# A change to a kernel

A Trainium2 kernel in raw Bass. Each change is traced through the code before it is run; then its result is given, and at the end why.

## The inputs

From the reference program:

~~~python
kernel_name = 'mk_prb_d1_jaxref_r8_c63ea5'
~~~

The reference program's inputs, by name, type and shape:

~~~text
L0_attn_x: float32 [4, 1024, 128]
L0_attn_W_attn: float32 [128, 384]
L0_attn_b_attn: float32 [384]
L0_attn_W_proj: float32 [128, 128]
L0_attn_b_proj: float32 [128]
L0_attn_score_gain: float32 []
L0_ffn_gate_w: float32 [128, 8]
L0_ffn_gate_b: float32 [8]
L0_ffn_w1: float32 [8, 128, 256]
L0_ffn_b1: float32 [8, 256]
L0_ffn_w2: float32 [8, 128, 256]
L0_ffn_b2: float32 [8, 256]
L0_ffn_wg: float32 [8, 256, 256]
L0_ffn_bg: float32 [8, 256]
L0_ffn_w3: float32 [8, 256, 128]
L0_ffn_b3: float32 [8, 128]
~~~

## The kernel

This version passes the check below. Parts that the changes do not touch are left out, as marked.

~~~python
from contextlib import ExitStack
import concourse.bass as bass
from concourse import mybir
F32 = mybir.dt.float32
BF16 = mybir.dt.bfloat16
I32 = mybir.dt.int32
ALU = mybir.AluOpType
ACT = mybir.ActivationFunctionType
AX = mybir.AxisListType.X
P = 128
LN_EPS = 1e-5
SMALL = 1e-6
HUGE = 1e30
TINY = 1e-37
HALF = 512
TERMS = ((0, 3, 0), (3, 5, 1), (5, 6, 2))
NK = 6
VW = 10
SUM_R, SUM_U = 8, 9
def wait(engine, semaphore, value):
    if isinstance(value, int) and value <= 0:
        return
    engine.wait_ge(semaphore, value)
def layer_kernel(nc, x, w_attn, b_attn, w_proj, b_proj, score_gain, gate_w, gate_b,
                 w1, b1, w2, b2, wg, bg, w3, b3, out):
    B, T, C = x.shape
    E, _, F = w1.shape
    H = 16
    D = C // H
    N = B * T
    NT = N // P
    TB = T // P
    assert C == P and D == 8 and F == 2 * P
    TOPK = 2
    NX = -(-(N * TOPK + E * (P - 1)) // P)
    NX += -NX % 4
    XW = C + 2
    NQ = B * H // 4
    CH = T // HALF
    STEPS = [(c, j) for c in range(CH) for j in range(TB) if P * j < HALF * (c + 1)]
    NS = len(STEPS)
    NH = 2 * NS
    LOW = [max(0, P * j - HALF * c) for c, j in STEPS]
    DIAG = [P * j >= HALF * c for c, j in STEPS]
    ND = 2 * sum(DIAG)
    masks_to = lambda y: y // NH * ND + sum(DIAG[z // 2] for z in range(y % NH + 1))
    PIECES, MCOLS = [], TB - 1
# ... lines 48 to 63 left out
    NP = len(PIECES)
    ENDS = [max(k for k in range(NS) if STEPS[k][0] == c) for c in range(CH)]
    LAST = [2 * max(k for k in range(NS) if STEPS[k][0] == c) + 1 for c in range(CH)]
    PLAN = ["V", "VA", "V", "VA", "V", "VA", "VA", "VA", "", "V", "", "", "V", "", "", "",
            "V", "VA", "V", "VA", "V", "VA", "VA", "VA"]
    PIECE_OF = [(h, e) for h in range(NH) for e in PLAN[h]]
    assert len(PIECE_OF) == NP
    R_POOL = {1, 3, 5, 7, 8, 10, 12, 14, 17, 19, 21, 23}
    RLAG, AVLAG = 2, 5
    NU, NW = 8, 8
    NSLOT, NPB = 5, 2
    QUAD_SLOTS = -(-4 * NS // NSLOT) * NSLOT
    slot_of = lambda n: n % (4 * NS) % NSLOT
    def slot_free(n):
        q, k = divmod(n, 4 * NS)
        v = q * QUAD_SLOTS + k - NSLOT
        return v // QUAD_SLOTS * 4 * NS + min(v % QUAD_SLOTS + 1, 4 * NS)
    def pieces_done(m, engine):
        q, k = divmod(m, NP)
        return q * sum(e == engine for _, e in PIECE_OF) + sum(e == engine for _, e in PIECE_OF[:k + 1])
    NE = B - 1
    MID = NQ // 2 - 1
    def by_pool(i, y):
        if isinstance(i, int) and (i == 0 and y < POOL_FROM or i > 0 and y < 0):
            return False
        return y % NH in R_POOL
    POOL_FROM = 2 * NH - 8
    DRAIN = ((0, 1), (2, 3), (4, 5))
    ROUTE_M, ROUTE_PLACES, ROUTE_STEPS = 13, 30, 33
    ctx = ExitStack()
    with ctx:
        def sb(name, shape, dt=F32):
            return ctx.enter_context(nc.sbuf_tensor(name, shape, dt))
        def sem(name):
            return ctx.enter_context(nc.semaphore(name))
        def dram(name, shape, dt=F32):
            return nc.dram_tensor(name, shape, dt, kind="Internal").ap()
# ... lines 101 to 127 left out
        xn = xn_row[:, :, 0:C]
# ... lines 129 to 135 left out
        gate_v, gate_p = sb("gate_v", [P, 1]), sb("gate_p", [P, NX])
        msum = sb("msum", [P, NQ, 4, MCOLS])
        weights = ExitStack()
        w12, wgs, w3s, b12, bgs, b3s = [weights.enter_context(nc.sbuf_tensor(name, shape, F32)) for name, shape in (
            ("w12", [P, E, 2 * F]), ("wgs", [P, E, 2, F]), ("w3s", [P, E, 2, C]),
            ("b12", [P, E, 2 * F]), ("bgs", [P, E, F]), ("b3s", [P, E, C]))]
        weights.close()
        xr = xn
        x_t, xnT_all = [weights.enter_context(nc.sbuf_tensor(name, shape, F32)) for name, shape in (
            ("x_t", [P, NT, C]), ("xnT_all", [P, B, T]))]
        qkf = x_t[:, :, :].rearrange("p n c -> p (n c)").rearrange("p (a s t) -> p a s t", a=2, s=2)
        xnb = [weights.enter_context(nc.sbuf_tensor(f"xnb{i}", [P, TB, C], F32)) for i in range(2)]
        xnT = [weights.enter_context(nc.sbuf_tensor(f"xnT{i}", [P, T], F32)) for i in range(2)]
        vb = [weights.enter_context(nc.sbuf_tensor(f"vb{i}", [P, 4, TB, 4, VW], F32)) for i in range(2)]
        rest = weights.enter_context(nc.sbuf_tensor("rest", [P, 2, T], F32))
        weights.close()
        gat = sb("gat", [P, 2, NT, C])
        mrow_l, sums_l, fw_l = sb("mrow_l", [P, 1, H, TB]), sb("sums_l", [P, 2, 1, P]), sb("fw_l", [P, 3, P])
        yT_l = sb("yT_l", [P, T])
        sb("rest_of_weights", [P, E * (7 * F + 3 * C) - 2 * NT * C - T - 6 * P])
        xt = [xt4[:, i, :] for i in range(4)]
        bank = [ctx.enter_context(nc.psum_tensor(f"bank{i}", [P, 2, HALF], F32)) for i in range(4)]
        c_pool, c_vec = sem("constants_pool"), sem("constants_vec")
        w_in, w_ffn = sem("small_weights_in"), sem("ffn_weights_in")
        x_in, w_late = sem("x_in"), sem("late_weights_in")
        s_gain = sem("gain_sign")
        ln_v, ln_s = sem("ln_vector"), sem("ln_sqrt")
        xnb_ready, tr_done, xnT_ready = sem("xnb_ready"), sem("xn_transposed"), sem("xnT_ready")
        xnT_kept = sem("xnT_kept")
        q_mm, k_mm, v_mm, g_mm = sem("q_mm"), sem("k_mm"), sem("v_mm"), sem("gate_mm")
        qk_f = sem("qk_float_ready")
        v_ev, lg_ev, k_mean, m_mm = sem("v_evacuated"), sem("logits_evacuated"), sem("k_mean"), sem("k_mean_mm")
        part_a, part_v, part_p = sem("part_rounded"), sem("part_rest"), sem("last_part_rounded")
        part_out = [sem(f"parts_stored{b}") for b in range(B)]
        v_out = [sem("v_stored0"), sem("v_stored1")]
        route, r_mm, r_exp = sem("route"), sem("route_mm"), sem("route_exp")
        z_out, row_end, xs_out = sem("xs_emptied"), sem("row_ends"), sem("xs_scattered")
        qk_in = [sem("quad_in0"), sem("quad_in1")]
        s_ready, u_ready, w_done, w_mask = sem("scores_ready"), sem("u_ready"), sem("w_done"), sem("w_masked")
        r_ready = [sem(f"r_ready{i}") for i in range(NW)]
        r_used, u_used = sem("r_used"), sem("u_used")
        acc_ev = sem("acc_evacuated")
        y_out, s_out = [sem("y_stored0"), sem("y_stored1")], [sem("sums_stored0"), sem("sums_stored1")]
# ... lines 179 to 181 left out
        f = {n: sem("ffn_" + n) for n in
             ("tx", "cx", "mx", "bx", "z", "tz", "cz", "mg", "bg", "sl", "ts", "cs", "my", "by", "wy")}
        rows_in = sem("row_info_in")
        m_row = sem("piece_sums_by_row")
# ... lines 186 to 189 left out
        B_POOL = 2
# ... lines 191 to 194 left out
        def tmp(name, shape, dt=F32):
            return phase.enter_context(nc.sbuf_tensor(name, shape, dt))
        st = tmp("st", [P, TB, 6])
        mvb = tmp("mvb", [P, TB, 2])
        mv = tmp("mv", [P, NT, 2])
        lnw = tmp("lnw", [P, 5, NT])
# ... lines 201 to 209 left out
        phase.enter_context(nc.sbuf_tensor("before_parts", [P, (NU + NW) * 2 * HALF - (B - 1) * 3 * T], F32))
        parts = tmp("parts", [P, B, 2, 3, T], BF16)
        phase.close()
        U = [tmp(f"U{i}", [P, 2, HALF]) for i in range(NU)]
        W = [tmp(f"W{i}", [P, 2, HALF]) for i in range(NW)]
# ... lines 215 to 218 left out
        QS = [tmp(f"QS{i}", [P, 2, T], BF16) for i in range(2)]
        KS = [tmp(f"KS{i}", [P, 4, T], BF16) for i in range(2)]
        VS = [tmp(f"VS{i}", [P, TB, 4, VW]) for i in range(2)]
# ... lines 222 to 235 left out
        x_v = x.rearrange("b (t p) c -> p (b t) c", p=P)
# ... lines 237 to 242 left out
        def rows_of(ap, n):
            return ap.to_broadcast([P, n])
        score = lambda n: bank[slot_of(n) // 2][:, slot_of(n) % 2, :]
        piece = lambda m: bank[2 + m % NPB][:, 1, :]
        def piece_sums(engine, bs, to, quads):
            for e in "VA":
                engine.wait_ge(p_used[e], pieces_done(NP * quads - 1, e))
            by_n = msum[:, :, :, :].rearrange("p (b q) g n -> p n b (q g)", b=B)
            for n in range(TB):
                if n == TB - 1:
                    engine.memset(to[:, :, :, n], 0.0).then_inc(m_row, 1)
                elif TB - 1 + n < MCOLS:
                    engine.tensor_tensor(to[:, :, :, n], by_n[:, n, bs, :], by_n[:, TB - 1 + n, bs, :], ALU.add).then_inc(m_row, 1)
                else:
                    engine.tensor_copy(to[:, :, :, n], by_n[:, n, bs, :]).then_inc(m_row, 1)
        def rest_of(engine, b):
            for n in range(2):
                for s in (1, 0):
                    engine.wait_ge(part_a, 4 * b + 2 * n + 2 - s)
                    if n == 0:
                        wait(engine, part_p, 2 * b - s)
                    else:
                        engine.wait_ge(part_v, 4 * b + 2 - s)
                    engine.tensor_tensor(rest[:, s, :], rest[:, s, :] if n else qkf[:, b % 2, s, :],
                                         parts[:, b, s, n, :], ALU.subtract).then_inc(part_v, 1)
        def experts(engine, t):
            at = 4 * (t - 1) if not isinstance(t, int) or t else 0
            return nc.values_load_multi_w_load_instructions(
                te[0:1, at:at + 8] if isinstance(at, int) else te[0:1, bass.ds(at, 8)], engines=[engine],
                min_val=0, max_val=E - 1, skip_runtime_bounds_check_because="te is a minimum with E - 1")[1]
        block = ctx.enter_context(nc.Block())
        @block.sync
        def _(sp):
            for b in range(B):
                wait(sp, x_in, 16 * b)
                sp.dma_start(x_t[:, b * TB:(b + 1) * TB, :], x_v[:, b * TB:(b + 1) * TB, :]).then_inc(x_in, 16)
            sp.wait_ge(c_pool, 13)
            empty_rows = xs_d.rearrange("(k four p) c -> p k four c", four=4, p=P)
            for k in range(4):
                sp.dma_start(empty_rows[:, :, k, :], xt4[:, k:k + 1, :].to_broadcast([P, NX // 4, XW])).then_inc(z_out, 16)
            with sp.Fori(0, B // 2) as i:
                for par in range(2):
                    sp.wait_ge(v_ev, i * 2 + par + 3)
                    for hq in range(4):
                        sp.dma_start(v_d[i * 8 + par * 4 + hq].rearrange("p t n -> p (t n)"),
                                     vb[par][:, hq].rearrange("p t g n -> p (t g n)")).then_inc(v_out[par], 16)
            def load_quad(q, par):
                for r in range(2):
                    rows = slice(64 * r, 64 * r + NK * D)
                    sp.dma_start(QS[par][rows, :, :], qk_q[0, q, r]).then_inc(qk_in[par], 16)
                    sp.dma_start(KS[par][rows, r::2, :], qk_q[1, q, r]).then_inc(qk_in[par], 16)
                sp.dma_start(VS[par][:, :, :, :].rearrange("p t g n -> p t (g n)"), v_d[q]).then_inc(qk_in[par], 16)
            def store_quad(q, i, par):
                sp.wait_ge(acc_ev, (q + 1) * CH)
                for k, at in enumerate((SUM_R, SUM_U)):
                    sp.dma_start(s_q[q, k], yq[par][at::32, :, :].rearrange("g c n -> g (c n)")).then_inc(s_out[par], 16)
                for g in range(4):
                    sp.dma_start(y_d[q * 4 + g], yq[par][32 * g:32 * g + D, :, :].rearrange("p c n -> p (c n)"),
                                 ).then_inc(y_out[par], 16)
            for b in range(B):
                for s in (1, 0):
                    sp.wait_ge(part_p, 2 * b + 2 - s)
                    for k, to, part in TERMS:
                        some = parts[:, b, 1, 0:to - k, :] if s else \
                            parts[:, b, 0, part:part + 1, :].to_broadcast([P, to - k, T])
                        sp.dma_start(qk_d[s, b * P:(b + 1) * P, k:to, :], some).then_inc(part_out[b], 16)
                if b == 1:
                    for par in range(2):
                        sp.wait_ge(v_out[par], 64 * (B // 2) + 1)
                    sp.wait_ge(part_out[0], 96)
                    sp.wait_ge(c_vec, 10)
                    load_quad(0, 0)
            load_quad(1, 1)
            for b in range(B):
                sp.wait_ge(part_out[b], 96)
            for to, w in ((w12[:, :, 0:F], w1), (w12[:, :, F:2 * F], w2)):
                sp.dma_start(to, w.rearrange("e c n -> c e n")).then_inc(w_ffn, 16)
            for e in range(E):
                sp.dma_start(wgs[:, e, :, :], wg[e].rearrange("(k p) n -> p k n", p=P)).then_inc(w_ffn, 16)
                sp.dma_start(w3s[:, e, :, :], w3[e].rearrange("(k p) n -> p k n", p=P)).then_inc(w_ffn, 16)
            for to, v, n in ((b12[:, :, 0:F], b1, F), (b12[:, :, F:2 * F], b2, F), (bgs[:, :, :], bg, F), (b3s[:, :, :], b3, C)):
                sp.dma_start(to, v.rearrange("(a e) n -> a e n", a=1).to_broadcast([P, E, n])).then_inc(w_ffn, 16)
            def next_quad(i, par):
                store_quad(i * 2 + par, i, par)
                sp.wait_ge(u_used, i * (2 * NH) + (par + 1) * NH)
                load_quad(i * 2 + (par + 2), par)
            with sp.Fori(0, MID - 1) as i:
                for par in range(2):
                    next_quad(i, par)
# ... lines 332 to 335 left out
            def ffn_sp(i, k):
                wait(sp, f["tx"], i - 3)
                sp.dma_start(xt[k][:, :], xs_t[i]).then_inc(fx[k], 16)
            for i in range(8):
                ffn_sp(i, i % 4)
            def load_y(b):
                sp.dma_start(yT[b][:, :], y_d[b * H:(b + 1) * H].rearrange("h d t -> (h d) t")).then_inc(y_in[b], 16)
            def ffn_tiles_sp(lo, hi):
                with sp.Fori(lo, hi) as t:
                    for k in range(4):
                        ffn_sp(t * 4 + k, k)
# ... lines 347 to 354 left out
            ffn_tiles_sp(2, 3)
            sp.dma_start(xr[:, :, :], x_v).then_inc(x_again, 16)
            ffn_tiles_sp(3, 4)
            for b in range(NE):
# ... lines 359 to 394 left out
            def store(lo, hi):
                sp.dma_start(out_v[:, lo:hi, :], xr[:, lo:hi, :]).then_inc(res_out, 16)
# ... lines 397 to 406 left out
        def _(pool):
            pool.memset(ident[:, :], 0.0).then_inc(c_pool, 1)
            pool.memset(tri[:, :], 0.0).then_inc(c_pool, 1)
            pool.memset(ones[:, :], 1.0).then_inc(c_pool, 1)
            pool.memset(sel[:, :, :], 0.0).then_inc(c_pool, 1)
            pool.memset(xt4[:, :, :], 0.0).then_inc(c_pool, 1)
            pool.wait_ge(c_pool, 5)
            pool.iota(xt4[:, :, C], [[P, 4]], base=N * TOPK, channel_multiplier=1,
                      allow_small_or_imprecise_dtypes=True).then_inc(c_pool, 1)
            pool.affine_select(out=ident[:, :], in_=ident[:, :], compare_op=ALU.not_equal, fill=1.0, base=0,
                               pattern=[[-1, P]], channel_multiplier=1).then_inc(c_pool, 1)
            pool.affine_select(out=tri[:, :], in_=ones[:, :], compare_op=ALU.is_gt, fill=0.0, base=0,
                               pattern=[[1, P]], channel_multiplier=-1).then_inc(c_pool, 1)
            pool.affine_select(out=causal[:, :], in_=ones[:, :], compare_op=ALU.is_ge, fill=0.0, base=0,
                               pattern=[[1, P]], channel_multiplier=-1).then_inc(c_pool, 1)
            pool.affine_select(out=sel[:, :, :].rearrange("p a (m d) -> p a m d", d=D),
                               in_=sel[:, :, :].rearrange("p a (m d) -> p a m d", d=D), compare_op=ALU.not_equal, fill=1.0,
                               base=0, pattern=[[-1, TB], [-TB, H], [0, D]], channel_multiplier=1).then_inc(c_pool, 1)
            pool.iota(iota8[:, :], [[1, E]], base=-E, channel_multiplier=0,
                      allow_small_or_imprecise_dtypes=True).then_inc(c_pool, 1)
            pool.iota(iota_t[:, :], [[P, NT]], base=0, channel_multiplier=0,
                      allow_small_or_imprecise_dtypes=True).then_inc(c_pool, 1)
            pool.iota(iota_x[:, :], [[1, NX + 4]], base=-1, channel_multiplier=0,
                      allow_small_or_imprecise_dtypes=True).then_inc(c_pool, 1)
            pool.wait_ge(c_pool, 13)
            rest_of(pool, 0)
            pool.wait_ge(z_out, 16 * 4)
            pool.wait_ge(route, ROUTE_STEPS)
            for k in range(TOPK):
                wait(pool, xs_out, 16 * k * NT)
                pool.iota(xn_row[:, :, C], [[P, NT]], base=k * N, channel_multiplier=1,
                          allow_small_or_imprecise_dtypes=True).then_inc(row_end, 1)
                pool.tensor_copy(xn_row[:, :, C + 1], prob[:, :, k]).then_inc(row_end, 1)
                pool.wait_ge(row_end, 2 * k + 2)
                for t in range(NT):
                    pool.indirect_dma_start(xs_d, bass.IndirectOffsetOnAxis(pos[:, k, t:t + 1], 0),
                                            xn_row[:, t, :], None).then_inc(xs_out, 16)
            def attention_pool(i, first, drain, start=0):
                for x in range(start, 2 * NH):
                    if not drain and DIAG[x % NH // 2]:
                        pool.wait_ge(w_done, i * (4 * NH) + 2 * (x + 1))
                        pool.tensor_tensor(W[x % NW][:, :, 0:P], W[x % NW][:, :, 0:P],
                                           causal[:, :].unsqueeze(1).to_broadcast([P, 2, P]),
                                           ALU.mult).then_inc(w_mask, 1)
                    y = x - 1
                    if (y < start and first) or (y >= 0 and drain) or not by_pool(i, y):
                        continue
                    w = HALF - LOW[y % NH // 2]
# ... lines 455 to 458 left out
                    pool.tensor_tensor(W[y % NW][:, :, 0:w], W[y % NW][:, :, 0:w], W[y % NW][:, :, 0:w],
                                       ALU.mult).then_inc(r_ready[y % NW], 1)
            pool.wait_ge(w_mask, masks_to(POOL_FROM - 1))
            attention_pool(0, True, False, POOL_FROM)
# ... lines 463 to 467 left out
            def x_and_bias(b):
                pool.wait_ge(x_again, 16)
                pool.wait_ge(w_late, 48)
                some = xr[:, b * TB:(b + 1) * TB, :]
                pool.tensor_tensor(some, some, bp[:, :].unsqueeze(1).to_broadcast([P, TB, C]), ALU.add).then_inc(res_x, 1)
            def times_scale(b):
                pool.wait_ge(y_in[b], 16)
                pool.wait_ge(sc_in[b], 16)
                pool.tensor_tensor(yT[b][:, :], yT[b][:, :], scale[b][:, :], ALU.mult).then_inc(yn_ready, 1)
            beside = [(4 + 2 * b, x_and_bias, b) for b in range(NE)] + [(10 + 2 * b, times_scale, b) for b in range(NE)]
            beside.append((16, x_and_bias, B - 1))
            done = 0
            for until, work, b in beside + [(NX // 4, None, 0)]:
                with pool.Fori(done, until) as t:
                    for k in range(4):
                        pool.wait_ge(f["wy"], (t * 4 + k + 1) * 2)
                        pool.tensor_tensor(gate_p[:, bass.ds(t * 4 + k, 1)], ones[:, 0:1], ones[:, 0:1], ALU.mult)
                        pool.indirect_dma_start(ys_d, bass.IndirectOffsetOnAxis(row_to[k][:, :], 0),
                                                yb[k][:, :], None).then_inc(fy[k], 16)
                if work:
                    work(b)
# ... lines 489 to 492 left out
            for b in range(B_POOL):
                tiles = slice(b * TB, (b + 1) * TB)
                pool.wait_ge(gathered[b], 16 * TOPK)
                for k in range(TOPK):
                    wait(pool, res_p, b * TOPK + k)
                    pool.tensor_tensor(xr[:, tiles, :], xr[:, tiles, :], gat[:, k, tiles, :], ALU.add).then_inc(res_p, 1)
        @block.scalar
        def _(act):
            act.dma_start(wa[:, :], w_attn).then_inc(w_in, 16)
            act.dma_start(gain[:, :], rows_of(score_gain, 1)).then_inc(w_in, 16)
            act.dma_start(bq[:, :], b_attn[0:C].rearrange("(p a) -> p a", a=1)).then_inc(w_in, 16)
            act.dma_start(bv[:, :], rows_of(row(b_attn[2 * C:3 * C]), C)).then_inc(w_in, 16)
            act.dma_start(wgate[:, :], gate_w).then_inc(w_in, 16)
            act.dma_start(bgate[:, :], rows_of(row(gate_b), E)).then_inc(w_late, 16)
            act.dma_start(wp[:, :], w_proj).then_inc(w_late, 16)
            act.dma_start(bp[:, :], rows_of(row(b_proj), C)).then_inc(w_late, 16)
            act.wait_ge(ln_v, 3 * B + 1)
            act.activation(lnw[:, 1, :], lnw[:, 0, :], ACT.Sqrt).then_inc(ln_s, 1)
            act.wait_ge(w_in, 16 * 5)
            act.activation(gsign[:, 0:1], gain[:, :], ACT.Sign).then_inc(s_gain, 1)
            act.activation(gsign[:, 1:2], gain[:, :], ACT.Abs).then_inc(s_gain, 1)
            act.wait_ge(s_gain, 1)
            act.activation(bq_s[:, :], bq[:, :], ACT.Copy, scale=gsign[:, 0:1]).then_inc(s_gain, 1)
            act.wait_ge(s_gain, 3)
            with act.Fori(0, B // 2) as i:
                for par in range(2):
                    act.wait_ge(ln_v, i * 2 + (3 * B + 8 + par))
                    act.copy(xnb[par][:, :, :], xn[:, bass.ds(i * 2 * TB + par * TB, TB), :]).then_inc(xnb_ready, 1)
                for par in range(2):
                    act.wait_ge(tr_done, i * 2 + par + 1)
                    act.activation(xnT[par][:, :], flat[par], ACT.Identity,
                                   accum_out=ksum[:, bass.ds(i * 2 + par, 1)]).then_inc(xnT_ready, 1)
                for par in range(2):
                    act.wait_ge(g_mm, i * 2 + par + 1)
                    act.copy(logit[:, bass.ds(i * 2 * TB + par * TB, TB), :].rearrange("p t e -> p (t e)"),
                             bank[par][:, 0, 0:TB * E]).then_inc(lg_ev, 1)
                for par in range(2):
                    act.wait_ge(xnT_ready, i * 2 + par + 1)
                    act.copy(xnT_all[:, bass.ds(i * 2 + par, 1), :].rearrange("p a t -> p (a t)"),
                             xnT[par][:, :]).then_inc(xnT_kept, 1)
            part_of = lambda b, s, n: parts[:, bass.ds(b, 1), s, n, :].rearrange("p a t -> p (a t)")
            with act.Fori(0, B // 2) as i:
                for par in range(2):
                    act.wait_ge(m_mm, i * 2 + par + 1)
                    act.activation(k_off[:, par:par + 1], bank[2][:, 0, 0:1], ACT.Copy, scale=-1.0 / T).then_inc(k_mean, 1)
# ... lines 538 to 552 left out
            for b in range(B - 1):
                act.wait_ge(part_out[b], 96)
            def attention_act(i, first, drain, xs=range(2 * NH)):
                for x in xs:
                    par, h = divmod(x, NH)
                    if not drain:
                        w = HALF - LOW[h // 2]
                        wait(act, u_used, i * (2 * NH) + (x - NU + 1))
                        for r in range(2):
                            act.wait_ge(s_ready, i * (4 * NH) + (2 * x + r + 1))
# ... lines 563 to 592 left out
            def msum_at(q, g, col):
                return msum[:, q, g, col:col + 1] if isinstance(q, int) else msum[:, bass.ds(q, 1), g, col]
# ... lines 595 to 597 left out
            def ffn_act(i, par, lo, hi):
                o = 1 - par
                if lo >= 0 and hi > 0:
                    act.wait_ge(f["tx"], i + 1)
                    wait(act, f["mx"], i - 1)
                    act.copy(xT[par][:, :], bank[0][:, 0, 0:P]).then_inc(f["cx"], 1)
                if lo >= 2 and hi > -2:
                    act.wait_ge(f["tz"], i - 1)
                    wait(act, f["mg"], i - 3)
                    act.copy(zT[par][:, :, :].rearrange("p a n -> p (a n)"), bank[1][:, 0, 0:F]).then_inc(f["cz"], 1)
                if lo >= 3 and hi > -3:
                    act.wait_ge(f["bg"], i - 2)
                    wait(act, f["ts"], i - 4)
                    act.activation(sg[o][:, :], gb[o][:, :], ACT.Silu).then_inc(f["sl"], 1)
                if lo >= 4 and hi > -4:
                    act.wait_ge(f["ts"], i - 3)
                    wait(act, f["my"], i - 5)
                    act.copy(sT[par][:, :, :].rearrange("p a n -> p (a n)"), bank[2][:, 0, 0:F]).then_inc(f["cs"], 1)
            for i in range(8):
# ... lines 617 to 628 left out
        def _(pe):
            pe.wait_ge(c_pool, 13)
            pe.wait_ge(w_in, 16 * 5)
            with pe.Fori(0, B // 2) as i:
# ... lines 633 to 649 left out
            def k_and_q(b):
                pe.wait_ge(xnT_kept, b + 1)
                for s, done in ((1, k_mm), (0, q_mm)):
                    pe.wait_ge(qk_f, b * 2 + 2 - s)
                    if s == 1:
                        pe.matmul(bank[2][:, 0, 0:1], wa[:, C:2 * C], ksum[:, bass.ds(b, 1)],
                                  start=True, stop=True).then_inc(m_mm, 1)
                    for c in range(CH):
                        last = pe.matmul(bank[1 - s][:, c, :], wa[:, s * C:(s + 1) * C],
                                         xnT_all[:, bass.ds(b, 1), c * HALF:(c + 1) * HALF].rearrange("p a t -> p (a t)"),
                                         start=True, stop=True)
                    last.then_inc(done, 1)
# ... lines 662 to 668 left out
            with pe.Fori(1, B) as b:
                k_and_q(b)
            def attention_pe(i, first, drain, xs=range(2 * NH)):
                for x in xs:
                    par, h = divmod(x, NH)
                    if not drain:
# ... lines 675 to 678 left out
                        for r in range(2):
                            wait(pe, w_done, i * (4 * NH) + slot_free(2 * x + r))
                            pe.matmul(score(2 * x + r)[:, 0:HALF - lo], KS[par][:, 2 * p + r, P * j:P * (j + 1)],
                                      QS[par][:, p, HALF * c + lo:HALF * (c + 1)], start=True, stop=True).then_inc(s_ready, 1)
                    for m, (at_h, e) in enumerate(PIECE_OF):
                        if not drain and at_h == h:
                            before = PIECE_OF[m - NPB][1]
                            wait(pe, p_used[before], i * pieces_done(2 * NP - 1, before)
                                 + pieces_done(par * NP + m - NPB, before))
                            at = 0
# ... lines 689 to 700 left out
                    if has_r:
                        if STEPS[y % NH // 2][1] == 0 and y % 2 == 0:
                            wait(pe, acc_ev, i * (2 * CH) + (y // NH * CH + STEPS[y % NH // 2][0]))
                        average(y, W[y % NW], False).then_inc(r_used, 1)
                        if y % NH in LAST:
                            average(y, U[y % NU], True).then_inc(u_used, 1)
            def average(y, src, of_u):
                c, j = STEPS[y % NH // 2]
                lo = LOW[y % NH // 2]
                for r in range(2):
                    g = y % 2 * 2 + r
                    last = pe.matmul(bank[3][32 * g:32 * g + VW, 0, lo:HALF],
                                     usel[:, :] if of_u else VS[y // NH % 2][:, j, g, :], src[:, r, 0:HALF - lo],
                                     start=(j == 0 and not of_u), stop=(y % NH // 2 in ENDS and of_u),
                                     skip_group_check=True)
                return last
# ... lines 717 to 725 left out
            def ffn_pe(i, t, k, lo, hi, expert):
                par, o = k % 2, 1 - k % 2
                if hi > 0:
                    pe.wait_ge(fx[k], (t + 1) * 16)
                    wait(pe, f["cx"], i)
                    pe.transpose(bank[0][:, 0, 0:P], xt[k][:, 0:C], ident[:, :]).then_inc(f["tx"], 1)
                if lo >= 1 and hi > -1:
                    e = expert(1)
                    pe.wait_ge(f["cx"], i)
                    wait(pe, f["bx"], i - 1)
                    pe.matmul(bank[0][:, 1, :], xT[o][:, :], w12[:, bass.ds(e, 1), :].rearrange("p a n -> p (a n)"),
                              start=True, stop=True).then_inc(f["mx"], 1)
                if lo >= 2 and hi > -2:
                    pe.wait_ge(f["z"], i - 1)
                    wait(pe, f["cz"], i - 2)
                    for h in range(2):
                        last = pe.transpose(bank[1][:, 0, h * P:(h + 1) * P], zb[par][:, h * P:(h + 1) * P], ident[:, :])
                    last.then_inc(f["tz"], 1)
                if lo >= 3 and hi > -3:
                    e = expert(3)
                    pe.wait_ge(f["cz"], i - 2)
                    wait(pe, f["bg"], i - 3)
                    for h in range(2):
                        last = pe.matmul(bank[1][:, 1, 0:F], zT[o][:, h, :],
# ... lines 750 to 752 left out
                if lo >= 4 and hi > -4:
                    pe.wait_ge(f["sl"], i - 3)
                    wait(pe, f["cs"], i - 4)
                    for h in range(2):
                        last = pe.transpose(bank[2][:, 0, h * P:(h + 1) * P], sg[par][:, h * P:(h + 1) * P], ident[:, :])
                    last.then_inc(f["ts"], 1)
                if lo >= 5:
                    e = expert(5)
                    pe.wait_ge(f["cs"], i - 4)
                    wait(pe, f["by"], i - 5)
                    for h in range(2):
                        last = pe.matmul(bank[2][:, 1, 0:C], sT[o][:, h, :],
# ... lines 765 to 772 left out
            def ffn_tiles_pe(lo, hi):
                with pe.Fori(lo, hi) as t:
                    es = experts(mybir.EngineType.PE, t)
                    for k in range(4):
                        ffn_pe(t * 4 + k, t, k, 9, 1, lambda back: es[k - back + 5])
# ... lines 778 to 782 left out
            for b in range(NE):
# ... lines 784 to 787 left out
                if b == 0:
                    pe.wait_ge(acc_ev, 2 * MID * CH)
                    pe.wait_ge(fin_v, 7 * NE)
                wait(pe, res_y, b)
                for t in range(TB):
                    last = pe.matmul(flat[3][:, t * C:(t + 1) * C], yT[b][:, t * P:(t + 1) * P], wp[:, :], start=True, stop=True)
# ... lines 794 to 811 left out
                for n in range(c * TB // CH, (c + 1) * TB // CH):
                    last = pe.matmul(flat[2][:, n * C:(n + 1) * C], yT_l[:, n * P:(n + 1) * P], wp[:, :], start=True, stop=True)
                last.then_inc(proj, 1)
        @block.vector
        def _(vec):
            vec.memset(usel[:, :], 0.0).then_inc(c_vec, 1)
            vec.memset(msum[:, :, :, :], 0.0).then_inc(c_vec, 1)
            for par in range(2):
                vec.memset(vb[par][:, :, :, :, :], 0.0).then_inc(c_vec, 1)
            vec.wait_ge(c_vec, 4)
            vec.memset(usel[:, SUM_U:SUM_U + 1], 1.0).then_inc(c_vec, 1)
            for par in range(2):
                vec.memset(vb[par][:, :, :, :, SUM_R], 1.0).then_inc(v_out[par], 1)
                vec.memset(gate_v[:, :], 0.0).then_inc(v_ev, 1)
                vec.wait_ge(v_ev, par + 1)
                vec.memset(rest[:, par, 0:1], 0.0).then_inc(qk_f, 1)
            for n, stored in enumerate((y_out, s_out)):
                vec.memset(k_off[:, n:n + 1], 0.0).then_inc(stored[1], 1)
            with vec.Fori(0, B) as b:
                tile = lambda t: bass.ds(b * TB + t, 1)
                vec.wait_ge(x_in, b * 16 + 16)
                for t in range(TB):
                    last = vec.bn_stats(st[:, t, :], x_t[:, tile(t), :].rearrange("p a c -> p (a c)"))
                last.then_inc(ln_v, 1)
                vec.wait_ge(ln_v, b * 3 + 1)
                vec.memset(gate_v[:, :], 0.0)
                for t in range(TB):
                    last = vec.bn_aggr(mvb[:, t, :], st[:, t, :])
                last.then_inc(ln_v, 1)
                vec.wait_ge(ln_v, b * 3 + 2)
                vec.tensor_copy(mv[:, bass.ts(b, TB), :], mvb[:, :, :]).then_inc(ln_v, 1)
            vec.wait_ge(ln_v, 3 * B)
            vec.tensor_scalar(lnw[:, 0, :], mv[:, :, 1], LN_EPS, None, ALU.add).then_inc(ln_v, 1)
            vec.wait_ge(ln_s, 1)
            vec.reciprocal(lnw[:, 2, :], lnw[:, 1, :]).then_inc(ln_v, 1)
            vec.wait_ge(ln_v, 3 * B + 2)
            vec.tensor_tensor(lnw[:, 3, :], lnw[:, 0, :], lnw[:, 2, :], ALU.mult).then_inc(ln_v, 1)
            vec.wait_ge(ln_v, 3 * B + 3)
            vec.tensor_tensor(lnw[:, 4, :], lnw[:, 3, :], lnw[:, 1, :], ALU.add).then_inc(ln_v, 1)
            vec.wait_ge(ln_v, 3 * B + 4)
            vec.reciprocal(lnw[:, 2, :], lnw[:, 4, :]).then_inc(ln_v, 1)
            vec.wait_ge(ln_v, 3 * B + 5)
            vec.tensor_scalar(lnw[:, 3, :], lnw[:, 2, :], 2.0, None, ALU.mult).then_inc(ln_v, 1)
            vec.wait_ge(ln_v, 3 * B + 6)
            vec.tensor_scalar(lnw[:, 4, :], mv[:, :, 0], 1.0, None, ALU.mult).then_inc(ln_v, 1)
            vec.wait_ge(ln_v, 3 * B + 7)
            with vec.Fori(0, B) as b:
                for t in range(TB):
                    at = bass.ds(b * TB + t, 1)
                    last = vec.tensor_scalar(xn[:, at, :].rearrange("p a c -> p (a c)"),
                                             x_t[:, at, :].rearrange("p a c -> p (a c)"),
                                             lnw[:, 4, at], lnw[:, 3, at], ALU.subtract, ALU.mult)
                last.then_inc(ln_v, 1)
            for par in range(2):
                vec.memset(QS[par][:, :, :], 0.0).then_inc(c_vec, 1)
                vec.memset(KS[par][:, :, :], 0.0).then_inc(c_vec, 1)
            vec.memset(gate_v[:, :], 0.0).then_inc(c_vec, 1)
            vec.wait_ge(w_in, 16 * 5)
            with vec.Fori(0, B // 2) as i:
                for par in range(2):
                    vec.wait_ge(v_mm, i * 2 + par + 1)
                    vec.wait_ge(v_out[par], i * 64 + 1)
                    for hq in range(4):
                        heads = lambda ap: ap[:, :, hq * 4 * D:(hq + 1) * 4 * D].rearrange("p t (g d) -> p t g d", d=D)
                        last = vec.tensor_tensor(vb[par][:, hq, :, :, 0:D], heads(flat[2 + par].rearrange("p (t c) -> p t c", c=C)),
                                                 heads(v_bias), ALU.add)
                    last.then_inc(v_ev, 1)
            steps = [0]
            def chain(*instructions):
                steps[0] += 1
                instructions[-1].then_inc(route, 1)
                vec.wait_ge(route, steps[0])
            by_e = lambda v: v.unsqueeze(2).to_broadcast([P, NT, E])
            e_of = iota8[:, :].unsqueeze(1).to_broadcast([P, NT, E])
            vec.wait_ge(c_pool, 13)
            vec.wait_ge(lg_ev, B)
            vec.wait_ge(w_late, 48)
            chain(vec.tensor_tensor(logit[:, :, :], logit[:, :, :], bgate[:, :].unsqueeze(1).to_broadcast([P, NT, E]), ALU.add))
            chain(vec.tensor_reduce(rs[:, 0, :], logit[:, :, :], AX, ALU.max))
            chain(vec.tensor_tensor(rt[0][:, :, :], logit[:, :, :], by_e(rs[:, 0, :]), ALU.is_equal))
# ... lines 892 to 948 left out
            def attention_vec(i, masks=0):
                def mask(x):
                    if 0 <= x < masks and DIAG[x % NH // 2]:
                        vec.wait_ge(w_done, i * (4 * NH) + 2 * (x + 1))
                        vec.tensor_tensor(W[x % NW][:, :, 0:P], W[x % NW][:, :, 0:P],
                                          causal[:, :].unsqueeze(1).to_broadcast([P, 2, P]), ALU.mult).then_inc(w_mask, 1)
                for x in range(2 * NH):
                    par, h = divmod(x, NH)
# ... lines 957 to 967 left out
                    w = HALF - LOW[h // 2]
                    wait(vec, r_used, i * (2 * NH) + (x - NW + 1))
                    for r in range(2):
                        vec.wait_ge(u_ready, i * (4 * NH) + (2 * x + r + 1))
                        vec.scalar_tensor_tensor(W[x % NW][:, r, 0:w], score(2 * x + r)[:, 0:w], 0.0,
                                                 U[x % NU][:, r, 0:w], ALU.max, ALU.mult).then_inc(w_done, 1)
                    mask(x - 1)
                mask(2 * NH - 1)
# ... lines 976 to 982 left out
            vec.wait_ge(s_gain, 4)
            vec.tensor_tensor(gsign[:, 3:4], gsign[:, 2:3], gsign[:, 2:3], ALU.mult).then_inc(s_gain, 1)
            vec.wait_ge(s_gain, 5)
            vec.wait_ge(rows_in, 16)
            vec.wait_ge(w_ffn, 16 * (2 * E + 6))
            def ffn_vec(i, t, k, lo, hi, expert):
                par, o = k % 2, 1 - k % 2
                at_6 = bass.ds(i - 6, 1) if not isinstance(i, int) else slice(i - 6, i - 5)
                if lo >= 1 and hi > -1:
# ... lines 992 to 995 left out
                    vec.wait_ge(f["bx"], i)
                    wait(vec, f["tz"], i - 2)
                    vec.tensor_tensor(zb[o][:, :], xb[o][:, 0:F], xb[o][:, F:2 * F], ALU.mult).then_inc(f["z"], 1)
                if lo >= 3 and hi > -3:
                    e = expert(3)
                    vec.wait_ge(f["mg"], i - 2)
                    wait(vec, f["sl"], i - 4)
                    vec.tensor_tensor(gb[o][:, :], bank[1][:, 1, 0:F], bgs[:, bass.ds(e, 1), :].rearrange("p a n -> p (a n)"),
                                      ALU.add).then_inc(f["bg"], 1)
                if lo >= 6:
                    vec.wait_ge(f["by"], i - 5)
                    vec.tensor_scalar(yb[k - 2][:, :], yb[k - 2][:, :], row_info[:, at_6, 1:2].rearrange("p a n -> p (a n)"), None,
                                      ALU.mult).then_inc(f["wy"], 1)
                    vec.tensor_copy(row_to[k - 2][:, :], row_info[:, at_6, 0:1].rearrange("p a n -> p (a n)")).then_inc(f["wy"], 1)
                if lo >= 5 and hi > -5:
                    e = expert(5)
                    vec.wait_ge(f["my"], i - 4)
                    wait(vec, fy[k - 1], (t + (k - 9) // 4 + 1) * 16)
                    vec.tensor_tensor(yb[k - 1][:, :], bank[2][:, 1, 0:C], b3s[:, bass.ds(e, 1), :].rearrange("p a n -> p (a n)"),
                                      ALU.add).then_inc(f["by"], 1)
# ... lines 1016 to 1018 left out
            def ffn_tiles_vec(lo, hi):
                with vec.Fori(lo, hi) as t:
                    es = experts(mybir.EngineType.DVE, t)
                    for k in range(4):
                        ffn_vec(t * 4 + k, t, k, 9, 1, lambda back: es[k - back + 5])
            def scales(at, ms, sums, fw):
                vec.tensor_tensor(fw[:, 1, :], sums[:, 1, :], ms, ALU.add).then_inc(fin_v, 1)
                vec.wait_ge(fin_v, at + 1)
                vec.tensor_scalar(fw[:, 2, :], fw[:, 1, :], 2.0 / T, SMALL, ALU.mult, ALU.add).then_inc(fin_v, 1)
                vec.wait_ge(fin_v, at + 2)
                vec.scalar_tensor_tensor(fw[:, 1, :], fw[:, 2, :], gsign[:, 3:4], fw[:, 2, :], ALU.mult, ALU.mult).then_inc(fin_v, 1)
                vec.wait_ge(fin_v, at + 3)
                vec.tensor_tensor(fw[:, 2, :], fw[:, 1, :], fw[:, 1, :], ALU.mult).then_inc(fin_v, 1)
                vec.wait_ge(fin_v, at + 4)
                vec.scalar_tensor_tensor(fw[:, 1, :], fw[:, 2, :], SMALL, sums[:, 0, :], ALU.mult, ALU.add).then_inc(fin_v, 1)
                vec.wait_ge(fin_v, at + 5)
                vec.tensor_scalar(fw[:, 2, :], fw[:, 1, :], TINY, None, ALU.max).then_inc(fin_v, 1)
                vec.wait_ge(fin_v, at + 6)
                vec.reciprocal(fw[:, 0, :], fw[:, 2, :]).then_inc(fin_v, 1)
            es = experts(mybir.EngineType.DVE, 2)
# ... lines 1039 to 1061 left out
            for k in range(TOPK):
                for b in range(B_POOL, B):
                    vec.wait_ge(res_x, B)
                    vec.wait_ge(gathered[b], 16 * TOPK)
                    wait(vec, res_v, (B - B_POOL) * k)
                    tiles = slice(b * TB, (b + 1) * TB)
                    vec.tensor_tensor(xr[:, tiles, :], xr[:, tiles, :], gat[:, k, tiles, :], ALU.add).then_inc(res_v, 1)
# ... lines 1069 to 1073 left out
            for c in range(CH):
                vec.wait_ge(rb_mm, c + 1)
                half = slice(c * HALF, (c + 1) * HALF)
                vec.tensor_tensor(yT_l[:, half], yT_l[:, half], flat[1][:, half], ALU.mult).then_inc(yn_ready, 1)
            for c in range(CH):
                vec.wait_ge(proj, NE + c + 1)
                some = xr[:, NE * TB + c * TB // CH:NE * TB + (c + 1) * TB // CH, :]
                vec.tensor_tensor(some, bank[2][:, c, :].rearrange("p (t c) -> p t c", c=C), some, ALU.add).then_inc(res_y, 1)
_INS = ["L0_attn_x", "L0_attn_W_attn", "L0_attn_b_attn", "L0_attn_W_proj", "L0_attn_b_proj", "L0_attn_score_gain",
        "L0_ffn_gate_w", "L0_ffn_gate_b", "L0_ffn_w1", "L0_ffn_b1", "L0_ffn_w2", "L0_ffn_b2", "L0_ffn_wg",
        "L0_ffn_bg", "L0_ffn_w3", "L0_ffn_b3"]
def kernel(**inputs):
# ... lines 1086 to 1090 left out
    for name in _INS:
# ... lines 1092 to 1095 left out
        args.append(nc.dram_tensor("in_" + name, a.shape, mybir.dt.from_np(a.dtype), kind="ExternalInput").ap())
    shape = np.asarray(inputs["L0_attn_x"]).shape
    args.append(nc.dram_tensor("out", shape, F32, kind="ExternalOutput").ap())
# ... lines 1099 to 1102 left out
~~~

## The check

Each version is built for the chip and then run in the instruction-level simulator with its race detector on. The run must end, and the outputs must be finite and agree with the reference within bounds. A version can fail by a data race, a semaphore race, a deadlock, NaN or inf, wrong values, a read of memory that it has not written, or a refusal by the build. The simulator fills memory that was never written with NaN and refuses most reads of bytes that still belong to an earlier tile.

## Change 1, to the kernel above

~~~diff
--- before.py
+++ after.py
@@ -157,7 +157,8 @@
         bank = [ctx.enter_context(nc.psum_tensor(f"bank{i}", [P, 2, HALF], F32)) for i in range(4)]
         c_pool, c_vec = sem("constants_pool"), sem("constants_vec")
         w_in, w_ffn = sem("small_weights_in"), sem("ffn_weights_in")
-        x_in, w_late = sem("x_in"), sem("late_weights_in")
+        x_in, w_late = [sem("x_in0"), sem("x_in1")], sem("late_weights_in")
+        xn_ready = [sem("xn_ready_vec"), sem("xn_ready_pool")]
         s_gain = sem("gain_sign")
         ln_v, ln_s = sem("ln_vector"), sem("ln_sqrt")
         xnb_ready, tr_done, xnT_ready = sem("xnb_ready"), sem("xn_transposed"), sem("xnT_ready")
@@ -274,8 +275,8 @@
         @block.sync
         def _(sp):
             for b in range(B):
-                wait(sp, x_in, 16 * b)
-                sp.dma_start(x_t[:, b * TB:(b + 1) * TB, :], x_v[:, b * TB:(b + 1) * TB, :]).then_inc(x_in, 16)
+                wait(sp, x_in[b % 2], b // 2 * 16)
+                sp.dma_start(x_t[:, b * TB:(b + 1) * TB, :], x_v[:, b * TB:(b + 1) * TB, :]).then_inc(x_in[b % 2], 16)
             sp.wait_ge(c_pool, 13)
             empty_rows = xs_d.rearrange("(k four p) c -> p k four c", four=4, p=P)
             for k in range(4):
@@ -310,7 +311,7 @@
                     for par in range(2):
                         sp.wait_ge(v_out[par], 64 * (B // 2) + 1)
                     sp.wait_ge(part_out[0], 96)
-                    sp.wait_ge(c_vec, 10)
+                    sp.wait_ge(c_pool, 17)
                     load_quad(0, 0)
             load_quad(1, 1)
             for b in range(B):
@@ -429,6 +430,16 @@
             pool.iota(iota_x[:, :], [[1, NX + 4]], base=-1, channel_multiplier=0,
                       allow_small_or_imprecise_dtypes=True).then_inc(c_pool, 1)
             pool.wait_ge(c_pool, 13)
+            pool.wait_ge(ln_v, 3 * B + 8)
+            with pool.Fori(0, B // 2) as i:
+                at = bass.ds(i * 2 * TB + TB, TB)
+                of_row = lambda k: lnw[:, k, at].unsqueeze(2).to_broadcast([P, TB, C])
+                pool.tensor_tensor(xn[:, at, :], x_t[:, at, :], of_row(4), ALU.subtract).then_inc(xn_ready[1], 1)
+                pool.wait_ge(xn_ready[1], i * 2 + 1)
+                pool.tensor_tensor(xn[:, at, :], xn[:, at, :], of_row(3), ALU.mult).then_inc(xn_ready[1], 1)
+            for par in range(2):
+                pool.memset(QS[par][:, :, :], 0.0).then_inc(c_pool, 1)
+                pool.memset(KS[par][:, :, :], 0.0).then_inc(c_pool, 1)
             rest_of(pool, 0)
             pool.wait_ge(z_out, 16 * 4)
             pool.wait_ge(route, ROUTE_STEPS)
@@ -516,7 +527,7 @@
             act.wait_ge(s_gain, 3)
             with act.Fori(0, B // 2) as i:
                 for par in range(2):
-                    act.wait_ge(ln_v, i * 2 + (3 * B + 8 + par))
+                    act.wait_ge(xn_ready[par], i * (1 + par) + (1 + par))
                     act.copy(xnb[par][:, :, :], xn[:, bass.ds(i * 2 * TB + par * TB, TB), :]).then_inc(xnb_ready, 1)
                 for par in range(2):
                     act.wait_ge(tr_done, i * 2 + par + 1)
@@ -827,19 +838,20 @@
                 vec.memset(rest[:, par, 0:1], 0.0).then_inc(qk_f, 1)
             for n, stored in enumerate((y_out, s_out)):
                 vec.memset(k_off[:, n:n + 1], 0.0).then_inc(stored[1], 1)
-            with vec.Fori(0, B) as b:
-                tile = lambda t: bass.ds(b * TB + t, 1)
-                vec.wait_ge(x_in, b * 16 + 16)
-                for t in range(TB):
-                    last = vec.bn_stats(st[:, t, :], x_t[:, tile(t), :].rearrange("p a c -> p (a c)"))
-                last.then_inc(ln_v, 1)
-                vec.wait_ge(ln_v, b * 3 + 1)
-                vec.memset(gate_v[:, :], 0.0)
-                for t in range(TB):
-                    last = vec.bn_aggr(mvb[:, t, :], st[:, t, :])
-                last.then_inc(ln_v, 1)
-                vec.wait_ge(ln_v, b * 3 + 2)
-                vec.tensor_copy(mv[:, bass.ts(b, TB), :], mvb[:, :, :]).then_inc(ln_v, 1)
+            with vec.Fori(0, B // 2) as i:
+                for par in range(2):
+                    first = i * 2 * TB + par * TB
+                    vec.wait_ge(x_in[par], i * 16 + 16)
+                    for t in range(TB):
+                        last = vec.bn_stats(st[:, t, :], x_t[:, bass.ds(first + t, 1), :].rearrange("p a c -> p (a c)"))
+                    last.then_inc(ln_v, 1)
+                    vec.wait_ge(ln_v, i * 6 + 3 * par + 1)
+                    vec.memset(gate_v[:, :], 0.0)
+                    for t in range(TB):
+                        last = vec.bn_aggr(mvb[:, t, :], st[:, t, :])
+                    last.then_inc(ln_v, 1)
+                    vec.wait_ge(ln_v, i * 6 + 3 * par + 2)
+                    vec.tensor_copy(mv[:, bass.ds(first, TB), :], mvb[:, :, :]).then_inc(ln_v, 1)
             vec.wait_ge(ln_v, 3 * B)
             vec.tensor_scalar(lnw[:, 0, :], mv[:, :, 1], LN_EPS, None, ALU.add).then_inc(ln_v, 1)
             vec.wait_ge(ln_s, 1)
@@ -853,19 +865,15 @@
             vec.wait_ge(ln_v, 3 * B + 5)
             vec.tensor_scalar(lnw[:, 3, :], lnw[:, 2, :], 2.0, None, ALU.mult).then_inc(ln_v, 1)
             vec.wait_ge(ln_v, 3 * B + 6)
-            vec.tensor_scalar(lnw[:, 4, :], mv[:, :, 0], 1.0, None, ALU.mult).then_inc(ln_v, 1)
+            vec.tensor_copy(lnw[:, 4, :], mv[:, :, 0]).then_inc(ln_v, 1)
             vec.wait_ge(ln_v, 3 * B + 7)
-            with vec.Fori(0, B) as b:
+            with vec.Fori(0, B // 2) as i:
                 for t in range(TB):
-                    at = bass.ds(b * TB + t, 1)
+                    at = bass.ds(i * 2 * TB + t, 1)
                     last = vec.tensor_scalar(xn[:, at, :].rearrange("p a c -> p (a c)"),
                                              x_t[:, at, :].rearrange("p a c -> p (a c)"),
                                              lnw[:, 4, at], lnw[:, 3, at], ALU.subtract, ALU.mult)
-                last.then_inc(ln_v, 1)
-            for par in range(2):
-                vec.memset(QS[par][:, :, :], 0.0).then_inc(c_vec, 1)
-                vec.memset(KS[par][:, :, :], 0.0).then_inc(c_vec, 1)
-            vec.memset(gate_v[:, :], 0.0).then_inc(c_vec, 1)
+                last.then_inc(xn_ready[0], 1)
             vec.wait_ge(w_in, 16 * 5)
             with vec.Fori(0, B // 2) as i:
                 for par in range(2):
~~~

### Trace

**Step 1. The diff, hunk by hunk.**
- Semaphores: `x_in` becomes a pair, and `xn_ready` is a new pair.
- sync, input loads: the load of batch `b` waits on and increments `x_in[b % 2]`.
- sync, before `load_quad(0, 0)`: the wait on `c_vec` 10 becomes `c_pool` 17.
- gpsimd: a new wait `ln_v >= 3 * B + 8`, a loop that normalises odd batches of `xn` in two `tensor_tensor` steps, and the four QS/KS memsets.
- scalar: the `xnb` copies wait on `xn_ready[par]` instead of `ln_v`.
- vector, statistics: the loop over `B` becomes `B // 2` trips of two parities, touching `st`, `mvb`, `mv` and `ln_v`.
- vector, normalisation: `lnw[:, 4, :]` is written by `tensor_copy`. The loop covers even batches only and increments `xn_ready[0]`. The QS/KS memsets and one `gate_v` memset leave.

**Step 2. Sizes.** `PLAN` has 24 entries indexed by `h` in `range(NH)`, so NH = 24 and NS = 12. With two column halves, the steps are 4 + 8 = 12, so T = 1024, TB = 8, CH = 2. The `beside` list is ordered only if 4+2b stops before 10 and 10+2b before 16, which fits NE = 3, B = 4. The counts below use B = 4, so 3B = 12; the argument also holds symbolically.

**Step 3. Input loads.** Do the split semaphores mix transfers? Load 0 waits 0 on `x_in[0]`, load 1 waits 0 on `x_in[1]`, load 2 waits for 16 on `x_in[0]`, load 3 for 16 on `x_in[1]`. Each semaphore has one transfer in flight. The Trainium skill's DMA page says that two transfers sharing a semaphore can satisfy a threshold early and that only the full 16 means landed. Here the increments of load 2 cannot begin until load 0 has posted all of its own, so `wait(sp, x_in[b % 2], b // 2 * 16)` closes the question. The vector waits are 16, 16, 32, 32, which match loads 0, 1, 2, 3.

**Step 4. Statistics loop.** Trip i=0, par=0: `bn_stats` raises `ln_v` to 1, the wait is 0+0+1 = 1, `bn_aggr` gives 2, the wait is 2, and the copy gives 3. par=1: stats 4, wait 3+1 = 4, aggr 5, wait 5, copy 6. Trip i=1: par=0 waits 7 and 8 and ends at 9; par=1 waits 10 and 11 and ends at 12. The final value is 12 = 3B. `first` runs through 0, 8, 16, 24, so `mv` is filled whole. The following `vec.wait_ge(ln_v, 3 * B)` is met.

**Step 5. The `ln_v` chain after the loop.** Each increment is counted.
- `lnw[:, 0, :]` add: 13, which releases scalar's `ln_v >= 3 * B + 1` and the Sqrt.
- `reciprocal` into row 2: 14.
- row 3 multiply: 15.
- row 4 add: 16.
- `reciprocal` into row 2: 17.
- row 3 times 2.0: 18.
- `tensor_copy` into row 4: 19.

Then `vec.wait_ge(ln_v, 3 * B + 7)` waits for 19 and passes. In the old code the next increment was the normalisation loop's `last.then_inc(ln_v, 1)`, which reached 20 after batch 0 and 23 after batch 3. That agrees with the old scalar wait `i * 2 + (3 * B + 8 + par)`, whose first value is 20. The new loop ends in `last.then_inc(xn_ready[0], 1)`, so `ln_v` stops at 19.

**Step 6. Who meets the pool's wait?** The added line is `pool.wait_ge(ln_v, 3 * B + 8)`, a wait for 20. The printed writers of `ln_v` are the vector lines of steps 4 and 5, ending at 3B + 7 = 19. Could an unseen line supply another? The old chain is exact: its waits 3B+1 through 3B+7 follow its own increments one for one, and the old scalar wait for batch 0 needs 3B + 8 to be batch 0's own increment. Nothing printed raises `ln_v` later, and the semaphore's name and users belong to layer norm. The wait is one higher than the count ever reached; gpsimd stops there, immediately after its `c_pool` 13.

**Step 7. What the stop holds up.** Scalar, i=0, par=0 waits `xn_ready[0] >= 1`, which vector supplies, and copies `xnb[0]`. par=1 waits `xn_ready[1] >= 0 * 2 + 2 = 2`. Only the pool's two `tensor_tensor` instructions raise `xn_ready[1]`, and they lie behind the stopped wait. Scalar therefore stops. Its transposed copies, which raise `xnT_ready`, never run, and the projections downstream do not complete. sync waits for `v_ev` at `i * 2 + par + 3`, so it needs vector's evacuations. No engine can raise `ln_v`: vector has left the chain and moves on to `v_mm`. The block cannot finish.

**Step 8. Would the new pool work itself be sound?** Is the arithmetic legal? `of_row(k)` broadcasts [P, TB] over C, giving [P, 8, 128] against `xn` and `x_t`; all are SBUF, so GpSimd may read them. Subtract, then `xn_ready[1]` at 1, wait `i * 2 + 1` = 1, multiply to 2; second trip 3, wait 3, then 4. Scalar's thresholds 2 and 4 match. Vector writes batches 0 and 2, pool 1 and 3, so their `xn` slices are disjoint.

**Step 9. QS and KS.** Constants give `c_pool` 13, four memsets give 17, and `sp.wait_ge(c_pool, 17)` matches. It is also unreachable because the memsets follow the stopped wait. Removing five vector increments leaves `c_vec` at 5 (four memsets plus the `usel` column). Whether an omitted line waits on `c_vec` above 5 cannot be read. Whether QS and KS share memory with earlier phase tensors depends on omitted lines as well.

**Step 10. Could a race be reported before the stop?** Vector's even-batch writes to `xn` are read by scalar only after `xn_ready[0]`. The rows of `lnw` are ordered by the waits through 19 before the loop. `x_t` is read after the full 16 counts. The first stretch up to the stop shows no unordered pair.

**Step 11. Weighing.** The pool's threshold of 3B + 8 outlived the increment that used to reach it, and `ln_v` halts at 3B + 7 on every schedule. Possible trouble in the omitted users of `c_vec` would likewise be a hang and ranks behind. The forecast is a deadlock: gpsimd waits on `ln_v`, scalar on `xn_ready[1]`, and the other engines on work behind them.

Verdict before the run: it deadlocks (chance of passing: 2 in 100).

### Result

The version deadlocked.

~~~text
DeadlockException: Deadlock detected!
simulate(): machine quiescent with 40 timeline(s) still parked — deadlock:
  core 0 I-11499: parked on SemWait { wait: SyncWait { sync_type: semaphore, id: 121, ant_name: Some("v_evacuated"), wait_mode: sem_ge_reg, wait_value: None, wait_reg: Some("SP_tmp_70") }, receive_overhead_ns: 0 }
  core 0 I-11611: parked on SemWait { wait: SyncWait { sync_type: semaphore, id: 108, ant_name: Some("xn_ready_pool"), wait_mode: sem_ge_reg, wait_value: None, wait_reg: Some("Activation_tmp_1809") }, receive_overhead_ns: 4 }
  core 0 I-11825: parked on SemWait { wait: SyncWait { sync_type: semaphore, id: 118, ant_name: Some("v_mm"), wait_mode: sem_ge_reg, wait_value: None, wait_reg: Some("DVE_tmp_7928") }, receive_overhead_ns: 11 }
  core 0 I-3846: parked on SemWait { wait: SyncWait { sync_type: semaphore, id: 112, ant_name: Some("xnb_ready"), wait_mode: sem_ge_reg, wait_value: None, wait_reg: Some("PE_tmp_3843") }, receive_overhead_ns: 29 }
[cut]
~~~

## Trying a fix

Step 6 found it: the pool's wait for `3 * B + 8` exceeds the final `ln_v` of 3B + 7. The message's `xn_ready_pool` (108) under `Activation_tmp_1809` is step 7's scalar wait; `v_evacuated`, `v_mm` and `xnb_ready` follow it. The pool's own line lies in the cut part, likely.

~~~diff
--- before.py
+++ after.py
@@ -431,5 +431,5 @@
                       allow_small_or_imprecise_dtypes=True).then_inc(c_pool, 1)
             pool.wait_ge(c_pool, 13)
-            pool.wait_ge(ln_v, 3 * B + 8)
+            pool.wait_ge(ln_v, 3 * B + 7)
             with pool.Fori(0, B // 2) as i:
                 at = bass.ds(i * 2 * TB + TB, TB)
~~~

Vector's copy into `lnw[:, 4, :]` raises `ln_v` to 3B + 7, so the pool starts with both rows 3 and 4 written. Its two steps per odd batch meet scalar's thresholds 2 and 4, and its memsets bring `c_pool` to 17. The remaining risk is an omitted wait on `c_vec` above 5 or on a higher `ln_v`, or an overlap of the early QS and KS memsets with phase tensors. These look unlikely. Chance of passing: 88 in 100.

The patched version passed the check.

The run confirms that the lower threshold ends the deadlock and that the outputs agree with the reference; the patched version was not run on a chip. The patch cures the fault and gives up nothing of the change: the pool still normalises the odd batches and clears QS and KS. The try's doubts about omitted `c_vec` and `ln_v` waits and about shared memory were guesses at left-out lines; the check found no fault there.

## Why change 1 failed

The rule comes from the code: a threshold must be a count that the semaphore's increments reach. Before the change the normalisation loop's `last.then_inc(ln_v, 1)` supplied count 3B + 8 after batch 0, and only scalar's `xnb` copies needed it. The pool needs no more than the copy into `lnw[:, 4, :]`, count 3B + 7. A chip would hang too, since the Trainium skill's page on debugging hangs lists unsatisfiable semaphore waits as a cause; not run there.

The trace in hindsight. The forecast was right. Steps 5 and 6 decided it, and step 7's prediction for scalar is borne out by the message. The counts 12, 19, 20 and 23 hold for B = 4, as do `c_pool` 17 and `c_vec` 5.

Step 9 left open an unseen wait on `c_vec` above 5 and whether QS and KS share memory with earlier tensors, both resting on left-out lines. The patched version differs from the failing one only in the threshold, so the check found neither doubt to be a fault. That says nothing of a chip.

To carry over. When a change moves an increment from one semaphore to another, recount the highest value the old semaphore still reaches and compare every remaining or new wait on it, including a threshold copied from the earlier scheme.
